# Separate product scratch for the secant correction in the segmented scan's rounds

A Trainium2 kernel in raw Bass, reviewed for correctness before it was run.

## The reference

~~~python
import numpy as np
import jax
import jax.numpy as jnp
def _softmax(x, axis=-1):
    return jax.nn.softmax(x, axis=axis)
def _gelu(x):
    return jax.nn.gelu(x, approximate=True)
def _silu(x):
    return jax.nn.silu(x)
def _sigmoid(x):
    return jax.nn.sigmoid(x)
def _layernorm(x, axis=-1, eps=1e-05):
    m = jnp.mean(x, axis=axis, keepdims=True)
    v = jnp.var(x, axis=axis, keepdims=True)
    return (x - m) / jnp.sqrt(v + eps)
def _scatter_add(tgt, idx, src, axis=0):
    return tgt.at[idx].add(src)
def _segment_sum(src, seg, n):
    return jax.ops.segment_sum(src, seg, n)
kernel_name = 'mk_recurrent_d1_jaxref_r8_ce7b84'
def setup_inputs(seed: int=0):
    np.random.seed(seed)
    _w = jnp.asarray
    def _L0_attn_setup():
        import jax, jax.numpy as jnp
        import numpy as np
        from jax.scipy.linalg import expm
        EPS = 1e-05
        def _layernorm(x, g, b):
            m = x.mean(-1, keepdims=True)
            v = ((x - m) ** 2).mean(-1, keepdims=True)
            return (x - m) / jnp.sqrt(v + EPS) * g + b
        H, S, K = (128, 64, 3)
        B, T = (4, 512)
        key = jax.random.key(seed)
        ks = jax.random.split(key, 12)
        sc = 0.02
        inp = {'x': jax.random.normal(ks[0], (B, T, H), jnp.float32), 'A': -jnp.abs(jax.random.normal(ks[1], (S, S), jnp.float32) * sc), 'dt_A': jnp.asarray(0.1, jnp.float32), 'B_w': jax.random.normal(ks[2], (S, H), jnp.float32) * sc, 'B_b': jnp.zeros((S,), jnp.float32), 'C_w': jax.random.normal(ks[3], (S, H), jnp.float32) * sc, 'C_b': jnp.zeros((S,), jnp.float32), 'D_w': jax.random.normal(ks[4], (H, S), jnp.float32) * sc, 'D_b': jnp.zeros((H,), jnp.float32), 'conv_w': jax.random.normal(ks[5], (H, 1, K), jnp.float32) * sc, 'conv_b': jnp.zeros((H,), jnp.float32), 'gate_w': jax.random.normal(ks[6], (2 * H, H), jnp.float32) * sc, 'gate_b': jnp.zeros((2 * H,), jnp.float32), 'ln_in_g': jnp.ones((H,), jnp.float32), 'ln_in_b': jnp.zeros((H,), jnp.float32), 'ln_st_g': jnp.ones((S,), jnp.float32), 'ln_st_b': jnp.zeros((S,), jnp.float32)}
        return inp
    _L0_attn_in = _L0_attn_setup()
    def _L0_ffn_setup():
        import jax, jax.numpy as jnp
        import numpy as np
        from jax.scipy.linalg import expm
        B, S, D, E, K, NROT = (2, 256, 128, 8, 2, 3)
        EPS = 1e-05
        def _gelu(x):
            return jax.nn.gelu(x, approximate=False)
        def _forward(x, ln_gamma, ln_beta, abel_w, abel_b, moe_gate_w, moe_gate_b, ew1, eb1, ew2, eb2, gens, gc_w, gc_b):
            residual = x
            mu = jnp.mean(x, axis=-1, keepdims=True)
            var = jnp.mean((x - mu) ** 2, axis=-1, keepdims=True)
            xn = (x - mu) * jax.lax.rsqrt(var + EPS) * ln_gamma + ln_beta
            abel_out = _gelu(xn @ abel_w + abel_b)
            logits = xn @ moe_gate_w + moe_gate_b
            topw, topi = jax.lax.top_k(logits, K)
            topw = jax.nn.softmax(topw, axis=-1)
            w_dense = jnp.sum(jax.nn.one_hot(topi, E, dtype=xn.dtype) * topw[..., None], axis=-2)
            h = _gelu(jnp.einsum('bsd,edh->ebsh', xn, ew1) + eb1[:, None, None, :])
            eo = jnp.einsum('ebsh,ehd->ebsd', h, ew2) + eb2[:, None, None, :]
            moe_out = jnp.einsum('ebsd,bse->bsd', eo, w_dense)
            for i in range(NROT):
                moe_out = moe_out @ expm(gens[i])
            combined = jnp.concatenate([abel_out, moe_out], axis=-1)
            gate = jax.nn.sigmoid(combined @ gc_w + gc_b)
            mixed = abel_out * (1.0 - gate) + moe_out * gate
            return residual + mixed
        key = jax.random.key(seed)
        ks = jax.random.split(key, 16)
        sc = 0.02
        x = jax.random.normal(ks[0], (B, S, D), jnp.float32)
        ln_gamma = 1.0 + sc * jax.random.normal(ks[1], (D,), jnp.float32)
        ln_beta = sc * jax.random.normal(ks[2], (D,), jnp.float32)
        abel_w = sc * jax.random.normal(ks[3], (D, D), jnp.float32)
        abel_b = sc * jax.random.normal(ks[4], (D,), jnp.float32)
        moe_gate_w = sc * jax.random.normal(ks[5], (D, E), jnp.float32)
        moe_gate_b = sc * jax.random.normal(ks[6], (E,), jnp.float32)
        ew1 = sc * jax.random.normal(ks[7], (E, D, 2 * D), jnp.float32)
        eb1 = sc * jax.random.normal(ks[8], (E, 2 * D), jnp.float32)
        ew2 = sc * jax.random.normal(ks[9], (E, 2 * D, D), jnp.float32)
        eb2 = sc * jax.random.normal(ks[10], (E, D), jnp.float32)
        g = sc * jax.random.normal(ks[11], (NROT, D, D), jnp.float32)
        gens = 0.5 * (g - jnp.swapaxes(g, -1, -2))
        gc_w = sc * jax.random.normal(ks[12], (2 * D, 1), jnp.float32)
        gc_b = sc * jax.random.normal(ks[13], (1,), jnp.float32)
        return dict(x=x, ln_gamma=ln_gamma, ln_beta=ln_beta, abel_w=abel_w, abel_b=abel_b, moe_gate_w=moe_gate_w, moe_gate_b=moe_gate_b, ew1=ew1, eb1=eb1, ew2=ew2, eb2=eb2, gens=gens, gc_w=gc_w, gc_b=gc_b)
    _L0_ffn_in = _L0_ffn_setup()
    _d = {'L0_attn_x': _L0_attn_in['x'], 'L0_attn_A': _L0_attn_in['A'], 'L0_attn_dt_A': _L0_attn_in['dt_A'], 'L0_attn_B_w': _L0_attn_in['B_w'], 'L0_attn_B_b': _L0_attn_in['B_b'], 'L0_attn_C_w': _L0_attn_in['C_w'], 'L0_attn_C_b': _L0_attn_in['C_b'], 'L0_attn_D_w': _L0_attn_in['D_w'], 'L0_attn_D_b': _L0_attn_in['D_b'], 'L0_attn_conv_w': _L0_attn_in['conv_w'], 'L0_attn_conv_b': _L0_attn_in['conv_b'], 'L0_attn_gate_w': _L0_attn_in['gate_w'], 'L0_attn_gate_b': _L0_attn_in['gate_b'], 'L0_attn_ln_in_g': _L0_attn_in['ln_in_g'], 'L0_attn_ln_in_b': _L0_attn_in['ln_in_b'], 'L0_attn_ln_st_g': _L0_attn_in['ln_st_g'], 'L0_attn_ln_st_b': _L0_attn_in['ln_st_b'], 'L0_ffn_ln_gamma': _L0_ffn_in['ln_gamma'], 'L0_ffn_ln_beta': _L0_ffn_in['ln_beta'], 'L0_ffn_abel_w': _L0_ffn_in['abel_w'], 'L0_ffn_abel_b': _L0_ffn_in['abel_b'], 'L0_ffn_moe_gate_w': _L0_ffn_in['moe_gate_w'], 'L0_ffn_moe_gate_b': _L0_ffn_in['moe_gate_b'], 'L0_ffn_ew1': _L0_ffn_in['ew1'], 'L0_ffn_eb1': _L0_ffn_in['eb1'], 'L0_ffn_ew2': _L0_ffn_in['ew2'], 'L0_ffn_eb2': _L0_ffn_in['eb2'], 'L0_ffn_gens': _L0_ffn_in['gens'], 'L0_ffn_gc_w': _L0_ffn_in['gc_w'], 'L0_ffn_gc_b': _L0_ffn_in['gc_b']}
    _x0 = _d['L0_attn_x']
    _d['L0_attn_x'] = jax.random.normal(jax.random.fold_in(jax.random.key(seed), 1), (8, 512, 128), dtype=_x0.dtype)
    del _x0
    return _d
def reference(L0_attn_x, L0_attn_A, L0_attn_dt_A, L0_attn_B_w, L0_attn_B_b, L0_attn_C_w, L0_attn_C_b, L0_attn_D_w, L0_attn_D_b, L0_attn_conv_w, L0_attn_conv_b, L0_attn_gate_w, L0_attn_gate_b, L0_attn_ln_in_g, L0_attn_ln_in_b, L0_attn_ln_st_g, L0_attn_ln_st_b, L0_ffn_ln_gamma, L0_ffn_ln_beta, L0_ffn_abel_w, L0_ffn_abel_b, L0_ffn_moe_gate_w, L0_ffn_moe_gate_b, L0_ffn_ew1, L0_ffn_eb1, L0_ffn_ew2, L0_ffn_eb2, L0_ffn_gens, L0_ffn_gc_w, L0_ffn_gc_b):
    def _L0_attn_ref(x, A, dt_A, B_w, B_b, C_w, C_b, D_w, D_b, conv_w, conv_b, gate_w, gate_b, ln_in_g, ln_in_b, ln_st_g, ln_st_b):
        import jax, jax.numpy as jnp
        import numpy as np
        from jax.scipy.linalg import expm
        EPS = 1e-05
        def _layernorm(x, g, b):
            m = x.mean(-1, keepdims=True)
            v = ((x - m) ** 2).mean(-1, keepdims=True)
            return (x - m) / jnp.sqrt(v + EPS) * g + b
        Bt, T, H = x.shape
        K = conv_w.shape[-1]
        pad = K // 2
        x_norm = _layernorm(x, ln_in_g, ln_in_b)
        xc = jnp.transpose(x_norm, (0, 2, 1))
        xc = jax.lax.conv_general_dilated(xc, conv_w, window_strides=(1,), padding=[(pad, pad)], dimension_numbers=('NCH', 'OIH', 'NCH'), feature_group_count=H)
        xc = xc + conv_b[None, :, None]
        x_norm = x_norm + jnp.transpose(xc, (0, 2, 1))
        gate_all = x_norm @ gate_w.T + gate_b
        gate, input_gate = (gate_all[..., :H], gate_all[..., H:])
        gate = jax.nn.sigmoid(gate)
        Bm = x_norm * jax.nn.sigmoid(input_gate) @ B_w.T + B_b
        Cm = x_norm @ C_w.T + C_b
        A_bar = expm(dt_A * A)
        def step(state, bc):
            b_t, c_t = bc
            s = state @ A_bar + b_t
            s = _layernorm(s, ln_st_g, ln_st_b)
            return (s, c_t * s)
        state0 = jnp.zeros((Bt, A.shape[0]), x.dtype)
        _, ys = jax.lax.scan(step, state0, (jnp.transpose(Bm, (1, 0, 2)), jnp.transpose(Cm, (1, 0, 2))))
        ssm = jnp.transpose(ys, (1, 0, 2))
        ssm = ssm @ D_w.T + D_b
        return ssm * gate
    def _L0_ffn_ref(x, ln_gamma, ln_beta, abel_w, abel_b, moe_gate_w, moe_gate_b, ew1, eb1, ew2, eb2, gens, gc_w, gc_b):
        import jax, jax.numpy as jnp
        import numpy as np
        from jax.scipy.linalg import expm
        B, S, D, E, K, NROT = (2, 256, 128, 8, 2, 3)
        EPS = 1e-05
        def _gelu(x):
            return jax.nn.gelu(x, approximate=False)
        def _forward(x, ln_gamma, ln_beta, abel_w, abel_b, moe_gate_w, moe_gate_b, ew1, eb1, ew2, eb2, gens, gc_w, gc_b):
            residual = x
            mu = jnp.mean(x, axis=-1, keepdims=True)
            var = jnp.mean((x - mu) ** 2, axis=-1, keepdims=True)
            xn = (x - mu) * jax.lax.rsqrt(var + EPS) * ln_gamma + ln_beta
            abel_out = _gelu(xn @ abel_w + abel_b)
            logits = xn @ moe_gate_w + moe_gate_b
            topw, topi = jax.lax.top_k(logits, K)
            topw = jax.nn.softmax(topw, axis=-1)
            w_dense = jnp.sum(jax.nn.one_hot(topi, E, dtype=xn.dtype) * topw[..., None], axis=-2)
            h = _gelu(jnp.einsum('bsd,edh->ebsh', xn, ew1) + eb1[:, None, None, :])
            eo = jnp.einsum('ebsh,ehd->ebsd', h, ew2) + eb2[:, None, None, :]
            moe_out = jnp.einsum('ebsd,bse->bsd', eo, w_dense)
            for i in range(NROT):
                moe_out = moe_out @ expm(gens[i])
            combined = jnp.concatenate([abel_out, moe_out], axis=-1)
            gate = jax.nn.sigmoid(combined @ gc_w + gc_b)
            mixed = abel_out * (1.0 - gate) + moe_out * gate
            return residual + mixed
        return _forward(x, ln_gamma, ln_beta, abel_w, abel_b, moe_gate_w, moe_gate_b, ew1, eb1, ew2, eb2, gens, gc_w, gc_b)
    x = L0_attn_x
    xn = _layernorm(x, axis=-1)
    s = _L0_attn_ref(xn, L0_attn_A, L0_attn_dt_A, L0_attn_B_w, L0_attn_B_b, L0_attn_C_w, L0_attn_C_b, L0_attn_D_w, L0_attn_D_b, L0_attn_conv_w, L0_attn_conv_b, L0_attn_gate_w, L0_attn_gate_b, L0_attn_ln_in_g, L0_attn_ln_in_b, L0_attn_ln_st_g, L0_attn_ln_st_b)
    g = _silu(_L0_ffn_ref(xn, L0_ffn_ln_gamma, L0_ffn_ln_beta, L0_ffn_abel_w, L0_ffn_abel_b, L0_ffn_moe_gate_w, L0_ffn_moe_gate_b, L0_ffn_ew1, L0_ffn_eb1, L0_ffn_ew2, L0_ffn_eb2, L0_ffn_gens, L0_ffn_gc_w, L0_ffn_gc_b))
    x = x + s * g
    return x
_drawn_inputs = setup_inputs
def setup_inputs(seed=0):
    import zlib
    import numpy as np
    out = dict(_drawn_inputs(seed))
    spreads = {'L0_attn_B_b': (0.0, 0.53),
     'L0_attn_C_b': (0.0, 0.676),
     'L0_attn_D_b': (0.0, 0.269),
     'L0_attn_conv_b': (0.0, 0.8),
     'L0_attn_gate_b': (0.0, 0.8),
     'L0_attn_ln_in_g': (1.0, 0.6),
     'L0_attn_ln_in_b': (0.0, 0.8),
     'L0_attn_ln_st_g': (1.0, 0.6),
     'L0_attn_ln_st_b': (0.0, 0.362)}
    factors = {'L0_attn_A': 8.0,
     'L0_attn_B_w': 8.0,
     'L0_attn_C_w': 3.028,
     'L0_attn_conv_w': 8.0,
     'L0_attn_gate_w': 8.0,
     'L0_ffn_ln_gamma': 8.0,
     'L0_ffn_ln_beta': 8.0,
     'L0_ffn_abel_w': 8.0,
     'L0_ffn_abel_b': 37.479,
     'L0_ffn_moe_gate_w': 8.0,
     'L0_ffn_moe_gate_b': 8.0,
     'L0_ffn_ew1': 8.0,
     'L0_ffn_eb1': 8.0,
     'L0_ffn_ew2': 8.0,
     'L0_ffn_eb2': 60.857,
     'L0_ffn_gens': 8.0,
     'L0_ffn_gc_w': 8.0}
    for name, (base, spread) in spreads.items():
        noise = np.random.default_rng([zlib.crc32(name.encode()), seed]).standard_normal(out[name].shape)
        drawn = base * np.exp(spread * noise) if base else spread * noise
        out[name] = jnp.asarray(drawn.astype(out[name].dtype))
    for name, factor in factors.items():
        out[name] = (out[name] * factor).astype(out[name].dtype)
    return out
~~~

## The kernel before

This version failed with a data race:

~~~text
RaceCondition: Single-core race (core 0)
WRITE(sqj) without proper synchronization with prior op WRITE(sqj) which is DVE instruction #772, but this WRITE is only synchronized with DVE instructions through #770.
Prior Instruction I-5548 : DVE TENSOR_TENSOR_REDUCE wait:S[secant_x]>=1 out=[dt.float32@sqj_set:[[64, 128], [1, 64]], dt.float32@secant_set:[[5, 128], [1, 1]]] in=[dt.float32@starts_set+192:[[320, 128], [1, 64]], dt.float32@starts_set+192:[[320, 128], [1, 64]], 0.000000000000000000000000000001, 1] isa_opcode=174 verify=True op_name=TENSOR_TENSOR_REDUCE rd1_en=True subdim=0 shape=CustomDveShape.TTSS imm2=0.0 row=1 perf_max=0 stateful=False 
Current Instruction I-5551 : DVE TENSOR_TENSOR_REDUCE out=[dt.float32@sqj_set:[[64, 128], [1, 64]], dt.float32@z_all_set+4:[[33, 128], [1, 1]]] in=[dt.float32@ring_set+192:[[512, 128], [1, 64]], dt.float32@ring_set+192:[[512, 128], [1, 64]], dt.float32@guess_set+37:[[66, 128], [1, 1]], dt.float32@guess_set+4:[[66, 128], [1, 1]]] isa_opcode=174 verify=True op_name=TENSOR_TENSOR_REDUCE rd1_en=True subdim=0 shape=CustomDveShape.TTSS imm2=0.0 row=1 perf_max=0 stateful=False 
~~~

Parts that the change does not touch are left out, as marked.

~~~python
from contextlib import ExitStack
import concourse.bass as bass
from concourse import mybir
ALU = mybir.AluOpType
ACT = mybir.ActivationFunctionType
AX_X = mybir.AxisListType.X
F32 = mybir.dt.float32
BF16 = mybir.dt.bfloat16
F32R = mybir.dt.float32r
P = 128
EPS = 1e-5
SCALE_STEPS = 5
TAYLOR = 10
UNROLL = 8
SEG = 16
ROUNDS = 5
MAGIC_ROUNDS = 2
TOLERANCE = 1e-5
ROOT_TOLERANCE = 4e-3
ds = bass.ds
ROOT_SCALE = 0.375 ** 0.5
ROOT_MAGIC = float(0x5F3759DF - 3051435)
ROOT_LINEAR = -1.25 / ROOT_SCALE
ROOT_CONST = 1.875
def build(nc, I, out):
    NB, T, H = I["L0_attn_x"].shape
    S = I["L0_attn_A"].shape[0]
    E, _, F = I["L0_ffn_ew1"].shape
    NROT = I["L0_ffn_gens"].shape[0]
    K = F // P
    SUB = T // P
    NS = NB * SUB
    L = T // SEG
    assert NB * SEG == P and L % UNROLL == 0 and S == 64
    assert H == P and T % P == 0 and F % P == 0 and NROT + 1 == 4 and SUB == 4 and E == 8
    with ExitStack() as ctx:
        sems = {}
        def sem(name):
            if name not in sems:
                sems[name] = ctx.enter_context(nc.semaphore(name))
            return sems[name]
        def sb(name, shape, dt=F32):
            return ctx.enter_context(nc.sbuf_tensor(name, shape, dt))
        banks = [ctx.enter_context(nc.psum_tensor(f"bank{i}", [P, 512], F32)) for i in range(8)]
# ... lines 45 to 106 left out
        X = sb("X", [P, NS, P])
# ... lines 108 to 118 left out
        CT = xaT[:, :, 0:2 * P].rearrange("p b (m n) -> p b m n", n=P)
# ... lines 120 to 126 left out
        XE, XT, EX, ET = (ex[:, i * 512:(i + 1) * 512].rearrange("p (m n) -> p m n", m=4) for i in range(4))
# ... lines 128 to 138 left out
        N_W = 19
# ... lines 140 to 542 left out
                            dve.wait_ge(sem("edges"), 4)
                        else:
                            dve.wait_ge(sem("affine"), n + 2)
                        o = conv_tile(n)
                        dve.scalar_tensor_tensor(out=o, in0=xpad[:, n * SUB:(n + 1) * SUB, :], scalar=conv_w[:, 0:1], in1=o, op0=ALU.mult, op1=ALU.add)\
                           .then_inc(sem("conv_before"), 1)
                    for i in tiles:
                        n = conv_order[i]
                        o = conv_tile(n)
                        dve.wait_ge(sem("conv_before"), i + 1)
                        dve.scalar_tensor_tensor(out=o, in0=xpad[:, n * SUB + 2:(n + 1) * SUB + 2, :], scalar=conv_w[:, 2:3], in1=o, op0=ALU.mult, op1=ALU.add)\
                           .then_inc(sem("conv"), 1)
                def gated(i):
                    n = conv_order[i]
                    dve.wait_ge(sem("gate_read"), i + 1)
                    dve.scalar_tensor_tensor(out=gi[:, n, :], in0=gi[:, n, :], scalar=1.0, in1=xaT[:, n, :], op0=ALU.add, op1=ALU.mult).then_inc(sem("gated"), 1)
                def B_copy(i):
                    g = group_order[i]
                    dve.wait_ge(sem("B_proj"), i + 1)
                    dve.tensor_tensor(Dv[:, g * 8:g * 8 + 8, :], banks[5 * (1 - i % 2)][:, :].rearrange("p (k n) -> p k n", n=S),
                                      bias_all[:, 2, :].unsqueeze(1).broadcast_to([P, 8, S]), ALU.add).then_inc(sem("B_copied"), 1)
                def norm_statistics(part):
                    if part == 0:
                        dve.wait_ge(sem("stats"), NB)
                        dve.tensor_tensor(mean, st[:, :, 1], st[:, :, 4], ALU.add)
                        dve.tensor_tensor(tmp, st[:, :, 1], st[:, :, 4], ALU.subtract)
                        step(dve.tensor_tensor(var, st[:, :, 2], st[:, :, 5], ALU.add), "norm_step")
                        dve.tensor_tensor(tmp2, tmp, tmp, ALU.mult)
                        dve.tensor_scalar(mean, mean, 0.5, None, ALU.mult)
                        step(dve.tensor_scalar(var, var, 1.0 / H, None, ALU.mult), "norm_step")
                        dve.scalar_tensor_tensor(out=var, in0=tmp2, scalar=0.25, in1=var, op0=ALU.mult, op1=ALU.add).then_inc(sem("var_ready"), 1)
                    elif part == 1:
                        dve.wait_ge(sem("std_ready"), 1)
                        step(dve.reciprocal(r1, tmp), "norm_step")
                        step(dve.tensor_tensor(tmp2, r1, r1, ALU.mult), "norm_step")
                        dve.tensor_tensor(tmp2, tmp2, var, ALU.mult).then_inc(sem("var_ready"), 1)
                        dve.scalar_tensor_tensor(out=nm1, in0=mean, scalar=-1.0, in1=r1, op0=ALU.mult, op1=ALU.mult)
                    else:
                        dve.wait_ge(sem("std_ready"), 2)
                        step(dve.reciprocal(rz, tmp), "norm_step")
                        step(dve.tensor_tensor(rz, rz, r1, ALU.mult), "norm_step")
                        step(dve.scalar_tensor_tensor(out=nmz, in0=mean, scalar=-1.0, in1=rz, op0=ALU.mult, op1=ALU.mult), "norm_step")
                dve.memset(D_wT[:, :, :], 0.0).then_inc(sem("D_zero"), 1)
                dve.wait_ge(sem("ident_ready"), 1)
                dve.tensor_reduce(first_col[:, :], ident[:, 0:P:SEG], AX_X, ALU.add)
                for c in range(2):
                    dve.tensor_copy(pick[:, c, :].rearrange("k (a i) -> k a i", a=4),
                                    ident[0:S, 32 * c:32 * c + 32].unsqueeze(1).broadcast_to([S, 4, 32]))
                dve.tensor_scalar(center[:, :], ident[0:S, 0:S], -1.0 / S, None, ALU.add)
                dve.wait_ge(sem("ones_ready"), 1)
                dve.tensor_copy(ones3[:, :], ones[0:3, :])
                dve.wait_ge(sem("expm_in"), 1)
                dve.wait_ge(sem("expm_zero"), 2)
                dve.tensor_copy(dt_col, banks[2][0:S, 0:1]).then_inc(sem("dt"), 1)
                half = 0.5 ** SCALE_STEPS
                dve.tensor_scalar(XE[:, 0:3, :], gens, half, None, ALU.mult)
                dve.tensor_scalar(XT[:, 0:3, :], banks[1][:, 0:384].rearrange("p (m n) -> p m n", m=3), half, None, ALU.mult)
                dve.wait_ge(sem("dt"), 1)
                dve.tensor_scalar(XE[0:S, 3, 0:S], A_in, dt_col, half, ALU.mult, ALU.mult)
                dve.tensor_scalar(XT[0:S, 3, 0:S], banks[1][0:S, 384:384 + S], dt_col, half, ALU.mult, ALU.mult).then_inc(sem("expm_arg"), 1)
                dve.wait_ge(sem("expm_arg"), 1)
                dve.scalar_tensor_tensor(out=EX, in0=XE, scalar=1.0 / TAYLOR, in1=ident4, op0=ALU.mult, op1=ALU.add).then_inc(sem("taylor"), 1)
                for k in range(TAYLOR - 1, 0, -1):
                    if k >= 6:
                        stats(2 * (9 - k))
                        stats(2 * (9 - k) + 1)
                    elif k >= 3:
                        norm_statistics(5 - k)
                    elif k == 2:
                        z_tile(0)
                    else:
                        z_tile(1)
                    dve.wait_ge(sem("taylor_product"), TAYLOR - k)
                    dve.scalar_tensor_tensor(out=EX, in0=banks[1][:, :].rearrange("p (m n) -> p m n", m=4), scalar=1.0 / k, in1=ident4,
                                             op0=ALU.mult, op1=ALU.add).then_inc(sem("taylor"), 1)
                dve.wait_ge(sem("weights_loaded"), 16 * N_W)
                dve.tensor_scalar(conv_w1, conv_w[:, 1:2], 1.0, None, ALU.add).then_inc(sem("half_columns"), 1)
                dve.tensor_scalar(bias_src[:, 0, :], ones[0:S, :], col["B_b"][0:S], None, ALU.mult)
                dve.tensor_scalar(bias_src[:, 1, :], ones[0:S, :], col["ln_st_b"][0:S], None, ALU.mult)
                for k in range(SCALE_STEPS):
                    if k < 3:
                        z_tile(2 * k + 2)
                        if k < 2:
                            z_tile(2 * k + 3)
                    elif k == 3:
                        z_tile(7)
                    else:
                        conv(0)
                    dve.wait_ge(sem("square_T"), k + 1)
                    dve.tensor_copy(EX, banks[1][:, :].rearrange("p (m n) -> p m n", m=4)).then_inc(sem("squared"), 1)
                dve.wait_ge(sem("squared"), SCALE_STEPS)
                step(dve.tensor_reduce(row_mean[0:S], EX[0:S, 3, 0:S], AX_X, ALU.add), "matrix_step")
                step(dve.tensor_scalar(row_mean[0:S], row_mean[0:S], 1.0 / S, None, ALU.mult), "matrix_step")
                dve.tensor_scalar(AbC[:, :], EX[0:S, 3, 0:S], row_mean[0:S], None, ALU.subtract).then_inc(sem("scan_matrix"), 1)
                dve.wait_ge(sem("rot23"), 1)
                dve.tensor_copy(R23[:, :], banks[1][:, 0:P]).then_inc(sem("rot23_copied"), 1)
                dve.wait_ge(sem("scan_matrix"), 1)
                dve.tensor_scalar(Mx[:, :], AbC[:, :], col["ln_st_g"][0:S], None, ALU.mult).then_inc(sem("scan_matrix"), 1)
                conv(1, 2)
                dve.wait_ge(sem("rot"), 1)
                dve.tensor_copy(Rall[:, :], banks[1][:, P:2 * P]).then_inc(sem("rot_copied"), 1)
                dve.wait_ge(sem("B_T"), 1)
                step(dve.tensor_reduce(row_mean_b, B_wT[:, :], AX_X, ALU.add), "matrix_step")
                step(dve.tensor_scalar(row_mean_b, row_mean_b, 1.0 / S, None, ALU.mult), "matrix_step")
                dve.tensor_scalar(B_wT[:, :], B_wT[:, :], row_mean_b, 0.5, ALU.subtract, ALU.mult).then_inc(sem("B_centred"), 1)
                gated(0)
                conv(3, 4)
                dve.wait_ge(sem("scan_bias"), 1)
                dve.tensor_copy(Mrep[:, :, :], banks[7][:, 2 * S:4 * S].rearrange("p (c n) -> p c n", c=2))
                dve.tensor_copy(bias_all[:, 0:2, :], banks[7][:, 0:2 * S].rearrange("p (c n) -> p c n", c=2)).then_inc(sem("bias_copied"), 1)
                gated(1)
                conv(5)
                dve.wait_ge(sem("bias_copied"), 1)
                dve.tensor_tensor(bias_all[:, 2, :], bias_all[:, 0, :], bias_all[:, 1, :], ALU.add).then_inc(sem("bias_sum"), 1)
                gated(2)
                conv(6, 7)
                for i in range(3, NB):
                    gated(i)
                dve.wait_ge(sem("bias_sum"), 1)
                dve.tensor_scalar(bias_all[:, 1, :], bias_all[:, 1, :], first_col[:, :], None, ALU.mult).then_inc(sem("first_bias"), 1)
                def largest(logits, m, r, onehot):
                    step(dve.tensor_reduce(m, logits, AX_X, ALU.max), "routing_step")
                    step(dve.tensor_tensor(onehot, logits, per_expert(m), ALU.is_equal), "routing_step")
                    step(dve.tensor_tensor(onehot, onehot, rank[:, :, :], ALU.mult), "routing_step")
                    step(dve.tensor_reduce(r, onehot, AX_X, ALU.max), "routing_step")
                    step(dve.tensor_tensor(onehot, rank[:, :, :], per_expert(r), ALU.is_equal), "routing_step")
                dve.wait_ge(sem("router"), NB)
                dve.wait_ge(sem("rank_ready"), 1)
                step(dve.tensor_tensor(lg, banks[6][:, 0:NS * E].rearrange("p (s e) -> p s e", s=NS),
                                       mgb_all.unsqueeze(1).broadcast_to([P, NS, E]), ALU.add), "routing_step")
                B_copy(0)
                largest(lg, m1, r_1, oh1)
                B_copy(1)
                step(dve.scalar_tensor_tensor(out=wd[:, :, :], in0=oh1, scalar=-3e38, in1=lg, op0=ALU.mult, op1=ALU.add), "routing_step")
                largest(wd[:, :, :], m2, r_2, oh2[:, :, :])
                dve.tensor_tensor(w1, m1, m2, ALU.subtract).then_inc(sem("margin"), 1)
                B_copy(2)
                B_copy(3)
                dve.wait_ge(sem("margin_tanh"), 1)
                dve.tensor_scalar(w1, tw, 0.5, 0.5, ALU.mult, ALU.add)
                step(dve.tensor_scalar(w2, tw, -0.5, 0.5, ALU.mult, ALU.add), "routing_step")
                dve.tensor_tensor(oh1, oh1, per_expert(w1), ALU.mult)
                step(dve.tensor_tensor(oh2[:, :, :], oh2[:, :, :], per_expert(w2), ALU.mult), "routing_step")
                dve.tensor_tensor(wd[:, :, :], oh1, oh2[:, :, :], ALU.add).then_inc(sem("weights"), 1)
                dve.wait_ge(sem("B_copied"), 4)
                dve.wait_ge(sem("first_bias"), 1)
                dve.tensor_tensor(Dv[:, 0, :], Dv[:, 0, :], bias_all[:, 1, :], ALU.subtract)
        STEPS = ROUNDS * L
        TILE_STEPS = STEPS // NB
        HALVES = 4 * E
        assert STEPS == NB * TILE_STEPS and TILE_STEPS >= 18
        ring = sb("ring", [P, UNROLL, S])
        rs = sb("rs", [P, UNROLL])
        wT = sb("wT", [P, S])
        roots = sb("roots", [P, 4])
        q_now, y_now, z_now, w_now = (roots[:, i:i + 1] for i in range(4))
        guess = sb("guess", [P, 2, L + 1])
        guess_scale, guess_eps = guess[:, 0], guess[:, 1]
        z_all = sb("z_all", [P, L + 1])
        sqj = sb("sqj", [P, S])
        ends = sb("ends", [P, S])
        starts = sb("starts", [P, 5, S])
        start_now, new_old, kept_old, secant_x, secant_y = (starts[:, i] for i in range(5))
        secant = sb("secant", [P, 5])
        x_square, x_inverse, x_dot, x_offset, x_factor = (secant[:, i:i + 1] for i in range(5))
        gaps = sb("gaps", [P, S + L])
        drift = sb("drift", [P, 1])
        drift1 = sb("drift1", [1, 1])
        agreed = sb("agreed", [1, 1], mybir.dt.int32)
        HALF = UNROLL // 2
        PER = L + 1
        BASE = ROUNDS * PER
        psY, psS, psF = banks[0][:, 0:S], banks[0][:, S:3 * S], banks[0][0:1, 3 * S:3 * S + P]
        psN, psN2, psK = banks[0][:, S:2 * S], banks[0][:, 2 * S:3 * S], banks[0][:, 5 * S:6 * S]
        I32 = mybir.dt.int32
        def state(r, k):
            return Wst[:, k, :] if r == ROUNDS - 1 else ring[:, k % UNROLL, :]
        def cubic(dve, out, z, y, name, count):
            dve.scalar_tensor_tensor(out=w_now, in0=z, scalar=ROOT_LINEAR, in1=z, op0=ALU.add, op1=ALU.mult).then_inc(sem("root_w"), 1)
            dve.wait_ge(sem("root_w"), count)
            dve.scalar_tensor_tensor(out=out, in0=w_now, scalar=ROOT_CONST, in1=y, op0=ALU.add, op1=ALU.mult).then_inc(sem(name), 1)
        def square(dve, q, prev):
            return dve.tensor_tensor_reduce(sqj[:, :], prev, prev, ROOT_SCALE / S, ROOT_SCALE * EPS, ALU.mult, ALU.add, q)
        def first_guess(dve, count):
            dve.tensor_scalar(y_now.bitcast(I32), q_now.bitcast(I32), -0.5, ROOT_MAGIC, ALU.mult, ALU.add).then_inc(sem("root_y"), 1)
            dve.wait_ge(sem("root_y"), count)
            dve.scalar_tensor_tensor(out=z_now, in0=y_now, scalar=y_now, in1=q_now, op0=ALU.mult, op1=ALU.mult).then_inc(sem("root_z"), 1)
            dve.wait_ge(sem("root_z"), count)
        def root(dve, r, k, prev):
            turn = r * L + k
            rho = Rho[:, k:k + 1]
            if r < MAGIC_ROUNDS:
                square(dve, q_now, prev).then_inc(sem("norm"), 1)
                dve.wait_ge(sem("norm"), turn)
                first_guess(dve, turn)
                cubic(dve, rho, z_now, y_now, "root", turn)
            else:
                z = z_all[:, k:k + 1]
                dve.tensor_tensor_reduce(sqj[:, :], prev, prev, guess_scale[:, k:k + 1], guess_eps[:, k:k + 1], ALU.mult, ALU.add, z)\
                   .then_inc(sem("norm"), 1)
                dve.wait_ge(sem("norm"), turn)
                cubic(dve, rho, z, rho, "root", turn)
        def vector_step(dve, r, k):
            turn = r * PER + k + 1
            prev = state(r, k - 1) if k else start_now
            dve.wait_ge(sem("state"), turn)
            dve.transpose(wT[:, :], prev).then_inc(sem("state_T"), 1)
            if k == 0:
                if r == ROUNDS - 1:
                    dve.wait_ge(sem("expert_bias"), 2 * NB // 2)
                dve.wait_ge(sem("product"), turn)
                dve.tensor_tensor(state(r, 0), psY, Dv[:, 0, :], ALU.add).then_inc(sem("state"), 1)
                return
            root(dve, r, k, prev)
            dve.wait_ge(sem("root"), r * L + k)
            dve.wait_ge(sem("product"), turn)
            dve.scalar_tensor_tensor(out=state(r, k), in0=psY, scalar=Rho[:, k:k + 1], in1=Dv[:, k, :],
                                     op0=ALU.mult, op1=ALU.add).then_inc(sem("state"), 1)
        def vector_boundary(dve, r):
            turn = (r + 1) * PER
            last = state(r, L - 1)
            dve.wait_ge(sem("state"), turn)
            root(dve, r, L, last)
            dve.wait_ge(sem("root"), (r + 1) * L)
            dve.tensor_scalar(ends[:, :], last, Rho[:, L:L + 1], None, ALU.mult).then_inc(sem("state_T"), 1)
            if MAGIC_ROUNDS - 1 <= r < ROUNDS - 1:
                dve.scalar_tensor_tensor(out=guess_scale[:, 1:], in0=Rho[:, 1:], scalar=ROOT_SCALE / S, in1=Rho[:, 1:], op0=ALU.mult, op1=ALU.mult)
                dve.scalar_tensor_tensor(out=guess_eps[:, 1:], in0=Rho[:, 1:], scalar=ROOT_SCALE * EPS, in1=Rho[:, 1:], op0=ALU.mult, op1=ALU.mult)\
                   .then_inc(sem("guess"), 1)
            dve.wait_ge(sem("product"), turn)
            if r < 2:
                dve.tensor_copy(kept_old if r == 0 else secant_y, psN2)
                if r == 1:
                    dve.tensor_copy(new_old, psN)
                dve.tensor_copy(start_now, psN).then_inc(sem("state"), 1)
            elif r < ROUNDS - 1:
                dve.wait_ge(sem("secant_offset"), r - 1)
                dve.tensor_tensor_reduce(sqj[:, :], secant_x, psN2, x_inverse, x_offset, ALU.mult, ALU.add, x_factor).then_inc(sem("secant_factor"), 1)
                dve.tensor_tensor(secant_y, psN, new_old, ALU.subtract).then_inc(sem("secant_y"), 1)
                dve.wait_ge(sem("secant_factor"), r - 1)
                dve.wait_ge(sem("secant_y"), r - 1)
                dve.scalar_tensor_tensor(out=start_now, in0=secant_y, scalar=x_factor, in1=psN, op0=ALU.mult, op1=ALU.add).then_inc(sem("state"), 1)
                dve.tensor_copy(new_old, psN).then_inc(sem("new_kept"), 1)
            else:
                dve.tensor_tensor(gaps[:, 0:S], psN, start_now, ALU.subtract).then_inc(sem("gap"), 1)
                dve.tensor_copy(ends[:, :], psN).then_inc(sem("gap"), 1)
            if MAGIC_ROUNDS - 1 <= r < ROUNDS - 1:
                dve.wait_ge(sem("guess"), r - MAGIC_ROUNDS + 2)
        def secant_part(dve, r, k):
            if r not in (2, 3):
                return
            if k == 2:
                if r == 2:
                    dve.tensor_tensor(secant_x, secant_y, kept_old, ALU.subtract).then_inc(sem("secant_x"), 1)
                else:
                    dve.wait_ge(sem("kept"), 1)
                    dve.tensor_tensor(secant_x, psK, kept_old, ALU.subtract).then_inc(sem("secant_x"), 1)
            elif k == 3:
                dve.wait_ge(sem("secant_x"), r - 1)
                dve.tensor_tensor_reduce(sqj[:, :], secant_x, secant_x, 1.0, 1e-30, ALU.mult, ALU.add, x_square).then_inc(sem("secant_square"), 1)
            elif k == 4:
                dve.wait_ge(sem("secant_square"), r - 1)
                dve.reciprocal(x_inverse, x_square).then_inc(sem("secant_inverse"), 1)
            elif k == 5:
                kept = secant_y if r == 2 else psK
                dve.tensor_tensor_reduce(sqj[:, :], secant_x, kept, 1.0, 0.0, ALU.mult, ALU.add, x_dot).then_inc(sem("secant_dot"), 1)
            elif k == 6:
                dve.wait_ge(sem("secant_dot"), r - 1)
                dve.wait_ge(sem("secant_inverse"), r - 1)
                dve.scalar_tensor_tensor(out=x_offset, in0=x_dot, scalar=-1.0, in1=x_inverse, op0=ALU.mult, op1=ALU.mult).then_inc(sem("secant_offset"), 1)
            elif k == 7 and r == 2:
                dve.tensor_copy(kept_old, secant_y).then_inc(sem("kept_moved"), 1)
        def vector_check(dve):
            dve.wait_ge(sem("gap"), 2)
            dve.tensor_scalar(gaps[:, S:S + L], z_all[:, 1:L + 1], TOLERANCE / ROOT_TOLERANCE / ROOT_SCALE, -TOLERANCE / ROOT_TOLERANCE, ALU.mult, ALU.add)\
               .then_inc(sem("gap"), 1)
            dve.wait_ge(sem("gap"), 3)
            dve.tensor_reduce(drift[:, 0:1], gaps[:, :], AX_X, ALU.max, apply_absolute_value=True).then_inc(sem("drift_col"), 1)
            dve.wait_ge(sem("drift_row"), 1)
            dve.tensor_reduce(drift1[:, 0:1], psF, AX_X, ALU.max).then_inc(sem("drift"), 1)
            dve.wait_ge(sem("drift"), 1)
            dve.tensor_scalar(agreed[:, :], drift1[:, 0:1], TOLERANCE, None, ALU.is_le).then_inc(sem("agreed"), 1)
        def tensor_step(pe, turn):
            pe.wait_ge(sem("state_T"), turn)
            pe.sem_inc(sem("tick"), 1)
            for c in range(2):
                for a in range(4):
                    q = slice(32 * a, 32 * a + 32)
                    t = pe.matmul(psY[q], wT[q, 32 * c:32 * c + 32], Mrep[q, c, :], start=(c == 0), stop=(c == 1))
            t.then_inc(sem("product"), 1)
        def tensor_boundary(pe, turn):
            pe.wait_ge(sem("state_T"), turn)
            pe.matmul(psN, shift[:, :], ends[:, :], start=True, stop=True)
            pe.matmul(psN2, shift2[:, :], ends[:, :], start=True, stop=True).then_inc(sem("product"), 1)
        def vector_round(dve, r):
            def step(turn, prev, u, d):
                dve.wait_ge(sem("state"), turn)
                dve.transpose(wT[:, :], prev).then_inc(sem("state_T"), 1)
                exact_root(turn - BASE, prev, rs[:, u:u + 1])
                dve.wait_ge(sem("product"), turn)
                dve.scalar_tensor_tensor(out=ring[:, u, :], in0=psY, scalar=rs[:, u:u + 1], in1=d, op0=ALU.mult, op1=ALU.add)\
                   .then_inc(sem("state"), 1)
            def exact_root(count, prev, out):
                square(dve, q_now, prev).then_inc(sem("exact_norm"), 1)
                dve.wait_ge(sem("exact_norm"), count)
                dve.tensor_scalar(y_now.bitcast(I32), q_now.bitcast(I32), -0.5, ROOT_MAGIC, ALU.mult, ALU.add).then_inc(sem("exact_y"), 1)
                dve.wait_ge(sem("exact_y"), count)
                dve.scalar_tensor_tensor(out=z_now, in0=y_now, scalar=y_now, in1=q_now, op0=ALU.mult, op1=ALU.mult).then_inc(sem("exact_z"), 1)
                dve.wait_ge(sem("exact_z"), count)
                dve.scalar_tensor_tensor(out=w_now, in0=z_now, scalar=ROOT_LINEAR, in1=z_now, op0=ALU.add, op1=ALU.mult).then_inc(sem("exact_w"), 1)
                dve.wait_ge(sem("exact_w"), count)
                dve.scalar_tensor_tensor(out=x_dot, in0=w_now, scalar=ROOT_CONST, in1=y_now, op0=ALU.add, op1=ALU.mult).then_inc(sem("exact_first"), 1)
                dve.wait_ge(sem("exact_first"), count)
                dve.scalar_tensor_tensor(out=z_now, in0=x_dot, scalar=x_dot, in1=q_now, op0=ALU.mult, op1=ALU.mult).then_inc(sem("exact_z2"), 1)
                dve.wait_ge(sem("exact_z2"), count)
                dve.scalar_tensor_tensor(out=w_now, in0=z_now, scalar=ROOT_LINEAR, in1=z_now, op0=ALU.add, op1=ALU.mult).then_inc(sem("exact_w2"), 1)
                dve.wait_ge(sem("exact_w2"), count)
                dve.scalar_tensor_tensor(out=out, in0=w_now, scalar=ROOT_CONST, in1=x_dot, op0=ALU.add, op1=ALU.mult).then_inc(sem("exact_root"), 1)
                dve.wait_ge(sem("exact_root"), count)
            at = BASE + r * PER
            dve.tensor_copy(ring[:, UNROLL - 1, :], ends[:, :]).then_inc(sem("state"), 1)
            dve.wait_ge(sem("state"), at + 1)
            dve.transpose(wT[:, :], ring[:, UNROLL - 1, :]).then_inc(sem("state_T"), 1)
            dve.memset(rs[:, 0:1], 1.0)
            dve.wait_ge(sem("stored"), r * (2 * L // HALF) + 2)
            dve.wait_ge(sem("product"), at + 1)
            dve.tensor_tensor(ring[:, 0, :], psY, Dv[:, 0, :], ALU.add).then_inc(sem("state"), 1)
            for k in range(1, UNROLL):
                if k == HALF:
                    dve.wait_ge(sem("stored"), r * (2 * L // HALF) + 4)
                step(at + k + 1, ring[:, k - 1, :], k, Dv[:, k, :])
            with dve.Fori(1, L // UNROLL) as j:
                for u in range(UNROLL):
                    if u % HALF == 0:
                        dve.wait_ge(sem("stored"), r * (2 * L // HALF) + j * 4 + 2 * (u // HALF) + 2)
                    dve.tensor_copy(ends[:, :], Dv[:, ds(j * UNROLL + u, 1), :].squeeze(1)).then_inc(sem("d_copied"), 1)
                    dve.wait_ge(sem("d_copied"), r * (L - UNROLL) + (j - 1) * UNROLL + u + 1)
                    step(at + j * UNROLL + u + 1, ring[:, (u - 1) % UNROLL, :], u, ends[:, :])
            last = ring[:, UNROLL - 1, :]
            dve.wait_ge(sem("state"), at + PER)
            exact_root(at + PER - BASE, last, Rho[:, L:L + 1])
            dve.tensor_scalar(ends[:, :], last, Rho[:, L:L + 1], None, ALU.mult).then_inc(sem("state_T"), 1)
            dve.wait_ge(sem("product"), at + PER)
            dve.wait_ge(sem("stored"), (r + 1) * (2 * L // HALF) + 2)
            dve.tensor_copy(ends[:, :], psN).then_inc(sem("new_start"), 1)
            dve.wait_ge(sem("new_start"), r + 1)
        def tensor_round(pe, r):
            with pe.Fori(0, L // UNROLL) as j:
                for u in range(UNROLL):
                    tensor_step(pe, BASE + r * PER + j * UNROLL + u + 1)
            tensor_boundary(pe, BASE + r * PER + PER)
        def pool_round(pool, r):
            with pool.Fori(0, L // UNROLL) as j:
                for h in range(2):
                    at = j * UNROLL + h * HALF
                    part = slice(h * HALF, (h + 1) * HALF)
                    pool.wait_ge(sem("state"), BASE + r * PER + j * UNROLL + (h + 1) * HALF + 1)
                    pool.tensor_copy(Wst[:, ds(at, HALF), :], ring[:, part, :]).then_inc(sem("stored"), 1)
                    pool.tensor_copy(Rho[:, ds(at, HALF)], rs[:, part]).then_inc(sem("stored"), 1)
        def fallback(eng, one_round):
            eng.wait_ge(sem("agreed"), 1)
            settled = eng.value_load(agreed[0:1, 0:1], min_val=0, max_val=1)
            with eng.If(settled < 1):
                with eng.Fori(0, SEG) as r:
                    one_round(eng, r)
            eng.end_ifs()
        gc_w_sum = gate_w[:, 0]
        junk = scratch[:, 0:2 * P].rearrange("p (a h) -> p a h", a=2)
        factor = gi_all[:, :, :].rearrange("p b (s h) -> p (b s) h", s=SUB)
        bH = banks[1:5]
        bE = banks[5:7]
        bR = banks[7]
        bR4 = bR[:, :].rearrange("p (s h) -> p s h", s=SUB)
        def vector_dot(dve, x, w, o, s, name):
            dve.tensor_tensor_reduce(junk[:, s % 2, :], x[:, s, :], w, 1.0, 0.0, ALU.mult, ALU.add, o[:, s:s + 1]).then_inc(sem(name), 1)
        def vector_mix(dve, n, s):
            if s == 0:
                dve.wait_ge(sem("difference"), n + 1)
            if s in (2, 3):
                dve.wait_ge(sem("dot_moe"), n * SUB + s - 1)
            if s < SUB:
                vector_dot(dve, diff, gc_w_all[:, P:2 * P], dot_d, s, "dot_moe")
            else:
                dve.wait_ge(sem("dot_moe"), (n + 1) * SUB)
                dve.wait_ge(sem("dot_abel"), (n + 1) * SUB)
                dve.tensor_tensor(gc, dot_a, dot_d, ALU.add).then_inc(sem("mix_dot"), 1)
        def scalar_mix(act, n, part):
            if part == 0:
                act.wait_ge(sem("mix_dot"), n + 1)
                act.activation(gg, gc, ACT.Tanh, scale=0.5, bias=half_gc_b).then_inc(sem("mix_tanh"), 1)
                act.wait_ge(sem("mix_tanh"), n + 1)
                act.activation(gg, gg, ACT.Copy, scale=0.5, bias=0.5).then_inc(sem("mix_gate"), 1)
                act.wait_ge(sem("mix_gate"), n + 1)
                for s in range(SUB):
                    t = act.activation(pulled[:, s, :], diff[:, s, :], ACT.Copy, scale=gg[:, s:s + 1])
                t.then_inc(sem("pulled"), 1)
            else:
                act.wait_ge(sem("ffn"), n + 1)
                act.activation(silu_t, base, ACT.Tanh, scale=0.5).then_inc(sem("silu_tanh"), 1)
        def pool_mix(pool, n, part):
            if part == 0:
                pool.wait_ge(sem("pulled"), n + 1)
                pool.wait_ge(sem("base"), n + 1)
                pool.tensor_tensor(base, base, pulled[:, :, :], ALU.add).then_inc(sem("ffn"), 1)
            elif part == 1:
                pool.wait_ge(sem("silu_tanh"), n + 1)
                pool.tensor_tensor(silu_t, silu_t, base, ALU.mult).then_inc(sem("silu_product"), 1)
            elif part == 2:
                pool.wait_ge(sem("silu_product"), n + 1)
                pool.tensor_tensor(base, silu_t, base, ALU.add).then_inc(sem("silu"), 1)
            elif part == 3:
                pool.wait_ge(sem("silu"), n + 1)
                pool.wait_ge(sem("gate"), n + 1)
                pool.tensor_tensor(gate_t, gate_t, base, ALU.mult).then_inc(sem("gate_product"), 1)
            else:
                pool.wait_ge(sem("gate_product"), n + 1)
                pool.tensor_tensor(factor[:, ds(n * SUB, SUB), :], gate_t, base, ALU.add).then_inc(sem("mixed"), 1)
        with nc.Block() as block:
            @block.tensor
            def _(pe):
                def layer1(n, e, k):
                    if k == 0:
                        pe.wait_ge(sem("hidden"), n * E + e + 1)
                    x_tile = [xf[:, a, n, :] for a in range(2)]
                    t = split_product(pe, bH[(e % 2) * 2 + k][:, :], [w[:, e, k * P:(k + 1) * P] for w in ew1], x_tile)
                    if k == K - 1:
# ... lines 969 to 1011 left out
                for r in range(ROUNDS):
                    for k in range(L):
                        tensor_step(pe, r * PER + k + 1)
                        if r == 3 and k == 0:
                            pe.matmul(psK, shift[:, :], start_now, start=True, stop=True).then_inc(sem("kept"), 1)
                        n, i = divmod(r * L + k, TILE_STEPS)
                        for h in range(-(-i * HALVES // TILE_STEPS), -(-(i + 1) * HALVES // TILE_STEPS)):
# ... lines 1019 to 1210 left out
_INS = ["L0_attn_x", "L0_attn_A", "L0_attn_dt_A", "L0_attn_B_w", "L0_attn_B_b", "L0_attn_C_w", "L0_attn_C_b", "L0_attn_D_w",
# ... lines 1212 to 1215 left out
def kernel(**inputs):
# ... lines 1217 to 1222 left out
    for name in _INS:
# ... lines 1224 to 1227 left out
        I[name] = nc.dram_tensor(f"in_{name}", a.shape, _mybir.dt.from_np(a.dtype), kind="ExternalInput").ap()
    out = nc.dram_tensor("out_0", inputs["L0_attn_x"].shape, _mybir.dt.float32, kind="ExternalOutput").ap()
# ... lines 1230 to 1233 left out
~~~

## The change

The scan runs five rounds over 16 segments per batch row, and in rounds 2 and 3 a per-partition secant step speeds up convergence of the segment start states. The secant reductions and the per-step norm reductions shared the throw-away product buffer `sqj`, which left two vector writes unordered. The change gives the three secant reductions their own buffer `sqk`, so that `sqj` belongs to the norm chain alone. No extra wait is added to the step's critical path.

~~~diff
--- before.py
+++ after.py
@@ -699,8 +699,9 @@
         guess = sb("guess", [P, 2, L + 1])
         guess_scale, guess_eps = guess[:, 0], guess[:, 1]
         z_all = sb("z_all", [P, L + 1])
         sqj = sb("sqj", [P, S])
+        sqk = sb("sqk", [P, S])
         ends = sb("ends", [P, S])
         starts = sb("starts", [P, 5, S])
         start_now, new_old, kept_old, secant_x, secant_y = (starts[:, i] for i in range(5))
         secant = sb("secant", [P, 5])
@@ -776,9 +777,9 @@
                     dve.tensor_copy(new_old, psN)
                 dve.tensor_copy(start_now, psN).then_inc(sem("state"), 1)
             elif r < ROUNDS - 1:
                 dve.wait_ge(sem("secant_offset"), r - 1)
-                dve.tensor_tensor_reduce(sqj[:, :], secant_x, psN2, x_inverse, x_offset, ALU.mult, ALU.add, x_factor).then_inc(sem("secant_factor"), 1)
+                dve.tensor_tensor_reduce(sqk[:, :], secant_x, psN2, x_inverse, x_offset, ALU.mult, ALU.add, x_factor).then_inc(sem("secant_factor"), 1)
                 dve.tensor_tensor(secant_y, psN, new_old, ALU.subtract).then_inc(sem("secant_y"), 1)
                 dve.wait_ge(sem("secant_factor"), r - 1)
                 dve.wait_ge(sem("secant_y"), r - 1)
                 dve.scalar_tensor_tensor(out=start_now, in0=secant_y, scalar=x_factor, in1=psN, op0=ALU.mult, op1=ALU.add).then_inc(sem("state"), 1)
@@ -798,15 +799,15 @@
                     dve.wait_ge(sem("kept"), 1)
                     dve.tensor_tensor(secant_x, psK, kept_old, ALU.subtract).then_inc(sem("secant_x"), 1)
             elif k == 3:
                 dve.wait_ge(sem("secant_x"), r - 1)
-                dve.tensor_tensor_reduce(sqj[:, :], secant_x, secant_x, 1.0, 1e-30, ALU.mult, ALU.add, x_square).then_inc(sem("secant_square"), 1)
+                dve.tensor_tensor_reduce(sqk[:, :], secant_x, secant_x, 1.0, 1e-30, ALU.mult, ALU.add, x_square).then_inc(sem("secant_square"), 1)
             elif k == 4:
                 dve.wait_ge(sem("secant_square"), r - 1)
                 dve.reciprocal(x_inverse, x_square).then_inc(sem("secant_inverse"), 1)
             elif k == 5:
                 kept = secant_y if r == 2 else psK
-                dve.tensor_tensor_reduce(sqj[:, :], secant_x, kept, 1.0, 0.0, ALU.mult, ALU.add, x_dot).then_inc(sem("secant_dot"), 1)
+                dve.tensor_tensor_reduce(sqk[:, :], secant_x, kept, 1.0, 0.0, ALU.mult, ALU.add, x_dot).then_inc(sem("secant_dot"), 1)
             elif k == 6:
                 dve.wait_ge(sem("secant_dot"), r - 1)
                 dve.wait_ge(sem("secant_inverse"), r - 1)
                 dve.scalar_tensor_tensor(out=x_offset, in0=x_dot, scalar=-1.0, in1=x_inverse, op0=ALU.mult, op1=ALU.mult).then_inc(sem("secant_offset"), 1)
~~~

## The check

The check is the build for the chip, then a run in the instruction-level simulator with its race detector on. The run must end, and the outputs must be finite and agree with the reference within bounds. The ways it can end:

A. it passes
B. a data race: two accesses to the same memory (SBUF, PSUM or DRAM) that nothing orders, a PSUM bank conflict among them
C. a semaphore race: a wait that different increments can meet, or an increment or clear that is not ordered with a wait and can change what the wait sees
D. deadlock or hang: instructions wait on each other for ever, whether the build finds the cycle, the simulator stops, or the run times out
E. NaN or inf turns up in an output or on the way
F. wrong values: finite, but they differ from the reference by more than the check allows
G. a read of memory that was never written or still holds another tile's data, or an access out of bounds
H. the build refuses the kernel: no space, an operand or instruction that the hardware rules do not allow, or a check of the builder such as low-precision accumulation
I. the chip stops the program with an error

## The review, before the run

**The reported pair.** `sqj` is now written only by `root` and `square`. Each of those writes increments `norm` (or `exact_norm`) and is waited for before the next one. `norm` rises L = 32 times a round and is waited at `r * L + k`, so the counts agree. This pair is closed.

**`sqk`.** It has three writers in each of rounds 2 and 3.
- The k = 3 write increments `secant_square`, which k = 4 waits for before the k = 5 write.
- The k = 5 write increments `secant_dot`, which k = 6 waits for before the boundary write.
- The boundary write increments `secant_factor`, waited at `r - 1` in the same boundary, before the next round's k = 3.

All are waited at 1 in round 2 and at 2 in round 3, and each is incremented once per round. This is safe.

**Secant columns and `starts` rows.**
- `x_square`, `x_inverse`, `x_dot`, `x_offset` and `x_factor` each have a wait between writer and reader, and between reader and next writer.
- `secant_x` is rewritten in round 3 only after `secant_factor` was waited for.
- `kept_old` is moved at k = 7 of round 2 and read at k = 2 of round 3, with many `state` waits between.
- The `new_old` copy follows the `start_now` increment. The `state` wait at k = 1 of the next round covers it, because vector instructions complete in order.
- `start_now` is read by the tensor engine for `psK`. The wait on `kept` precedes its rewrite.

**PSUM bank 0.** `psY`, `psN`, `psN2`, `psF` and `psK` all live in `banks[0]`. Everywhere else in the shown scan code the tensor and vector engines alternate on it. The vector engine reads `psY`, then transposes and raises `state_T`, and only then does the tensor engine write again. `tensor_boundary` raises `product` on its last matmul.

Round 3, k = 0 breaks that alternation. `tensor_step` raises `product` on its last `psY` matmul. The tensor engine then goes straight on to `pe.matmul(psK, shift[:, :], start_now, ...)`, with no wait.

At k = 0 the vector engine has no root to compute. It sits at `dve.wait_ge(sem("product"), turn)` and at once reads `psY` in `dve.tensor_tensor(state(r, 0), psY, Dv[:, 0, :], ALU.add)`. The columns are disjoint, 0–63 against 320–383, but bank and all four quadrants are the same. `kept` is first waited at k = 2, so nothing orders this write with this read.

The Trainium skill's "PSUM — Partial Sum Buffer" page says that accesses by two engines to one bank and quadrant collide even at different addresses, and must be guarded by bank. The old failure stopped at round 2, k = 4, so that run gives no evidence about round 3.

**Later `psK` reads.** The instruction order in the old message puts `secant_part(k)` after `vector_step(k)`. The reads at k = 2 and k = 5 therefore precede the next transpose and its `state_T`. They are safe.

**Numerics.** Segments with zero `secant_x` give a square of 1e-30, an inverse of 1e30 and zero dots, so the factor is 0 and finite. In round 3, `psK` is the shifted corrected start and `kept_old` the shifted round-2 start, which is consistent.

**Fallback.** `exact_root(turn - BASE, ...)` first waits for 2 when one increment has been made, since k = 0 calls no root. In the shown code that would hang. It runs only if `agreed` is 0, and five rounds with the secant step are presumably chosen to reach 1e-5.

**Build.** One extra [128, 64] fp32 tensor takes 256 bytes per partition. Shapes and dtypes match those of `sqj`.

The least trusted place is the `psK` matmul issued after `product` in round 3. The doubt is whether the detector orders PSUM by bank or only by bytes.

A 0.33, B 0.51, C 0.01, D 0.07, E 0.01, F 0.04, G 0.01, H 0.01, I 0.01

Forecast: B

## The result

The version failed with a data race.

~~~text
PsumBankConflict: PSUM bank conflict (core 0): DVE READ(bank0) and the earlier PE WRITE(bank0) both use PSUM bank 0, partitions 0-31, and nothing orders them: the earlier instruction is PE instruction #1700 and engine DVE is only synchronized with PE instructions through #1699. Two engines may not access one 2048-byte PSUM bank within the same 32-partition quadrant at the same time, reads included and whether or not their bytes overlap (here partitions 0-127 on PE and 0-127 on DVE): the bank is one single-ported RAM per partition and the hardware does not arbitrate. On trn2 the NEFF runs to completion and NRT reports TRAINIUM_NC_ERROR_TYPE_PSUM_COLLISION (NRT_EXEC_COMPLETED_WITH_ERR, code 1004), a colliding read can return corrupted data and a colliding Activation or DVE write is mostly dropped; measured for every pairing of a PE write, an Activation read or write and a DVE read or write in one block, clean across quadrants and across banks. Order the two with a semaphore wait, or put them on different banks. (neuron-cc's scheduler fences such pairs, in a pass concourse does not run; Tile serializes the accesses to each PSUM bank.)
Prior Instruction I-2781 :  PE Matmult out=[dt.float32@bank0_set+320:[[512, 128], [1, 64]]] in=[dt.float32@starts_set:[[320, 128], [1, 64]], dt.float32@shift_set:[[128, 128], [1, 128]]] start_tensor_calc=True stop_tensor_calc=True tile_size=(128, 128) tile_position=(0, 0)  update:S[kept]++1
Current Instruction I-5884 : DVE TensorTensor wait:S[product]>=100 out=[dt.float32@ring_set:[[512, 128], [1, 64]]] in=[dt.float32@bank0_set:[[512, 128], [1, 64]], dt.float32@Dv_set:[[2048, 128], [1, 64]]] op=AluOpType.add  update:S[state]++1
~~~

## The repair

A later version passed the same check. Against the failing version:

~~~diff
--- before.py
+++ after.py
@@ -774,45 +774,45 @@
             if r < 2:
                 dve.tensor_copy(kept_old if r == 0 else secant_y, psN2)
                 if r == 1:
                     dve.tensor_copy(new_old, psN)
                 dve.tensor_copy(start_now, psN).then_inc(sem("state"), 1)
             elif r < ROUNDS - 1:
                 dve.wait_ge(sem("secant_offset"), r - 1)
                 dve.tensor_tensor_reduce(sqk[:, :], secant_x, psN2, x_inverse, x_offset, ALU.mult, ALU.add, x_factor).then_inc(sem("secant_factor"), 1)
                 dve.tensor_tensor(secant_y, psN, new_old, ALU.subtract).then_inc(sem("secant_y"), 1)
+                dve.wait_ge(sem("secant_y"), r - 1)
+                if r == 2:
+                    dve.tensor_copy(new_old, psN)
                 dve.wait_ge(sem("secant_factor"), r - 1)
-                dve.wait_ge(sem("secant_y"), r - 1)
                 dve.scalar_tensor_tensor(out=start_now, in0=secant_y, scalar=x_factor, in1=psN, op0=ALU.mult, op1=ALU.add).then_inc(sem("state"), 1)
-                dve.tensor_copy(new_old, psN).then_inc(sem("new_kept"), 1)
             else:
                 dve.tensor_tensor(gaps[:, 0:S], psN, start_now, ALU.subtract).then_inc(sem("gap"), 1)
                 dve.tensor_copy(ends[:, :], psN).then_inc(sem("gap"), 1)
             if MAGIC_ROUNDS - 1 <= r < ROUNDS - 1:
                 dve.wait_ge(sem("guess"), r - MAGIC_ROUNDS + 2)
         def secant_part(dve, r, k):
             if r not in (2, 3):
                 return
-            if k == 2:
-                if r == 2:
-                    dve.tensor_tensor(secant_x, secant_y, kept_old, ALU.subtract).then_inc(sem("secant_x"), 1)
-                else:
+            if k == 1 and r == 3:
+                dve.tensor_copy(secant_y, psK).then_inc(sem("kept"), 1)
+            elif k == 2:
+                if r == 3:
                     dve.wait_ge(sem("kept"), 1)
-                    dve.tensor_tensor(secant_x, psK, kept_old, ALU.subtract).then_inc(sem("secant_x"), 1)
+                dve.tensor_tensor(secant_x, secant_y, kept_old, ALU.subtract).then_inc(sem("secant_x"), 1)
             elif k == 3:
                 dve.wait_ge(sem("secant_x"), r - 1)
                 dve.tensor_tensor_reduce(sqk[:, :], secant_x, secant_x, 1.0, 1e-30, ALU.mult, ALU.add, x_square).then_inc(sem("secant_square"), 1)
             elif k == 4:
                 dve.wait_ge(sem("secant_square"), r - 1)
                 dve.reciprocal(x_inverse, x_square).then_inc(sem("secant_inverse"), 1)
             elif k == 5:
-                kept = secant_y if r == 2 else psK
-                dve.tensor_tensor_reduce(sqk[:, :], secant_x, kept, 1.0, 0.0, ALU.mult, ALU.add, x_dot).then_inc(sem("secant_dot"), 1)
+                dve.tensor_tensor_reduce(sqk[:, :], secant_x, secant_y, 1.0, 0.0, ALU.mult, ALU.add, x_dot).then_inc(sem("secant_dot"), 1)
             elif k == 6:
                 dve.wait_ge(sem("secant_dot"), r - 1)
                 dve.wait_ge(sem("secant_inverse"), r - 1)
                 dve.scalar_tensor_tensor(out=x_offset, in0=x_dot, scalar=-1.0, in1=x_inverse, op0=ALU.mult, op1=ALU.mult).then_inc(sem("secant_offset"), 1)
             elif k == 7 and r == 2:
                 dve.tensor_copy(kept_old, secant_y).then_inc(sem("kept_moved"), 1)
         def vector_check(dve):
             dve.wait_ge(sem("gap"), 2)
             dve.tensor_scalar(gaps[:, S:S + L], z_all[:, 1:L + 1], TOLERANCE / ROOT_TOLERANCE / ROOT_SCALE, -TOLERANCE / ROOT_TOLERANCE, ALU.mult, ALU.add)\
@@ -1006,21 +1006,22 @@
                         layer1(n, 0, h)
                     elif m >= 2:
                         layer2(n, g, m - 2)
                     elif g < E - 1:
                         layer1(n, g + 1, m)
                     else:
                         layer2(n, E - 1, m)
                 for r in range(ROUNDS):
                     for k in range(L):
+                        if r == 3 and k == 1:
+                            pe.wait_ge(sem("state_T"), r * PER + k + 1)
+                            pe.matmul(psK, shift[:, :], start_now, start=True, stop=True)
                         tensor_step(pe, r * PER + k + 1)
-                        if r == 3 and k == 0:
-                            pe.matmul(psK, shift[:, :], start_now, start=True, stop=True).then_inc(sem("kept"), 1)
                         n, i = divmod(r * L + k, TILE_STEPS)
                         for h in range(-(-i * HALVES // TILE_STEPS), -(-(i + 1) * HALVES // TILE_STEPS)):
                             expert_half(n, h)
                         if i in (1, 3):
                             experts_bias(n, (i - 1, i))
                         if i in (9, 10):
                             abel_pre(n, (2 * i - 18, 2 * i - 17))
                         if i == 17:
                             gate_pre(n)
~~~

## Which parts matter

Each of these was run through the same check:

- the repair without its part at lines 783 to 786 (from `dve.wait_ge(sem("secant_factor"), r - 1)`) of the failing version: passed the check
- the repair without its part at lines 808 to 809 (from `kept = secant_y if r == 2 else psK`) of the failing version: passed the check
- only the part of the repair at lines 1015 to 1017 (from `tensor_step(pe, r * PER + k + 1)`) of the failing version: deadlocked ("DeadlockException: Deadlock detected! / simulate(): machine quiescent with 11 timeline(s) still parked — deadlock: /   core 0 I-2833: parked on SemWait { wait: SyncWait { sync_type: semaphore, id: 181, ant_name: Some("state_T"), wait_mode: sem_ge_imm, wait_value: Some(103), wait_reg: None }, receive_overhead_ns: 12 }")
- the repair without its part at lines 795 to 800 (from `if k == 2:`) of the failing version: deadlocked ("DeadlockException: Deadlock detected! / simulate(): machine quiescent with 11 timeline(s) still parked — deadlock: /   core 0 I-2833: parked on SemWait { wait: SyncWait { sync_type: semaphore, id: 181, ant_name: Some("state_T"), wait_mode: sem_ge_imm, wait_value: Some(103), wait_reg: None }, receive_overhead_ns: 12 }")
- only the part of the repair at lines 783 to 786 (from `dve.wait_ge(sem("secant_factor"), r - 1)`) of the failing version: failed with a data race, as before
- only the part of the repair at lines 795 to 800 (from `if k == 2:`) of the failing version: failed with a data race, as before

## Why

**The fault.** It lies in lines the change does not touch. In round 3 the tensor engine runs `tensor_step(pe, r * PER + k + 1)` and then, at k = 0, `pe.matmul(psK, shift[:, :], start_now, start=True, stop=True).then_inc(sem("kept"), 1)`. `tensor_step` raises `product` on its last `psY` matmul, so the `psK` matmul comes, in program order, after the matmul whose completion releases the vector engine.

The vector engine's next access is `dve.tensor_tensor(state(r, 0), psY, Dv[:, 0, :], ALU.add)`, behind `dve.wait_ge(sem("product"), turn)`. With T = 512 and SEG = 16, L is 32 and PER is 33. For r = 3 and k = 0, `turn` is 3·33 + 0 + 1 = 100, which is the `wait:S[product]>=100` in the message.

The message places the write at `bank0_set+320`. That is 5·S with S = 64, the start of `psK`. The columns are disjoint from `psY`, but both operands cover partitions 0-127 of bank 0. The vector engine is synchronized with PE only through #1699, and the `psK` matmul is #1700. `kept` is first waited for at k = 2, too late to order this pair.

The change did what it was meant to do, since the old `sqj` message is gone. The old run stopped in round 2 at k = 4: `guess_set+37` is `guess_eps` column 4, and `S[secant_x]>=1` is r = 2. It never reached round 3.

**The repair.** Two of its parts are needed together.
- The tensor part (lines 1015 to 1017) moves the `psK` matmul to k = 1, before `tensor_step`, behind `pe.wait_ge(sem("state_T"), r * PER + k + 1)`, which is 101. The transpose that raises `state_T` to 101 itself waits for `state` 101, and the k = 0 read of `psY` raises that. So the write now follows the read. `product` 101 is raised by a later matmul, so the next vector read of bank 0 follows the write. In between, the vector engine computes the root from SBUF only.
- The vector part (lines 795 to 800) copies `psK` into `secant_y` at k = 1 and raises `kept` there, since the moved matmul no longer does.

This is a real order through semaphores, so it cures the conflict.

The runs of parts agree. The vector part alone left the race as before. The tensor part alone, and the repair without the vector part, both deadlocked. There `kept` has no raiser left, and the vector engine's order, as the instruction order in the old message implies (the loop itself is not printed), is `vector_step` for k = 2, then `dve.wait_ge(sem("kept"), 1)`, then the transpose of k = 3. That transpose would raise `state_T` to 3·33 + 3 + 1 = 103. The tensor engine waits for 103 at its k = 3 step, as the message prints. So the tensor engine waits for the vector engine, which waits for `kept`. The message does not print the vector engine's own wait; that is worked out from the code.

Each of the other two parts can be left out by itself. Without the boundary reordering (lines 783 to 786) the check passed, and without `secant_y` in place of `psK` at k = 5 (lines 808 to 809) it also passed. Leaving out both at once is not run.

**Smaller forms, not run.** One would keep `kept` on the moved matmul and drop the copy. Another would issue `psK` at k = 0 ahead of the `psY` matmuls, after `state_T` 100. The evidence does not settle either.

## On a chip

Yes, whenever the two accesses overlap in time: the Trainium skill's "PSUM — Partial Sum Buffer" page states that a matmul write and a vector read in one bank and quadrant, even at disjoint columns, raise a collision error (the run completes with status 1004) and that the read mostly returns wrong data. No chip run is shown, so how often these two would overlap is not known, although the matmul comes directly after the one whose completion releases the read.

## The review in hindsight

The review forecast B and named the exact pair. What decided it was following the tensor engine past the increment: "`tensor_step` raises `product` on its last `psY` matmul. The tensor engine then goes straight on to `pe.matmul(psK, shift[:, :], start_now, ...)`, with no wait." It then looked for the vector engine's next access to the bank, found it at k = 0 where no root stands in between, and saw that `kept` is waited for only at k = 2. The columns it gave, 320–383, match the message's `+320`.

It also noticed that the old run had stopped in round 2 at k = 4 and so said nothing about round 3. That kept it from taking the cure of `sqj` for a cure of the kernel.

The doubt it left open, whether the detector orders PSUM by bank or by bytes, is settled by the message: by bank and quadrant, "whether or not their bytes overlap". Its remark that the fallback would hang if entered is neither confirmed nor refuted by these runs.

## What to carry to other kernels

When a race report is repaired, read on past the point where that run stopped, because later trips have not been checked yet. For each PSUM bank, find the instruction that raises the releasing semaphore and ask what the same engine reads or writes in that bank after it; disjoint columns do not help within one bank and quadrant. When a matmul is moved to cure this, carry its semaphore increment along or give the semaphore a new raiser that is itself ordered after the matmul: here the move without one deadlocked.
